# A change to a kernel

A Trainium2 kernel in raw Bass for eight cores. Each change is traced through the code before it is run; then its result is given, and at the end why.

## The inputs

From the reference program:

~~~python
kernel_name = 'mk_seq_preln_d1_jaxref_2048_41bc7e'
def setup_inputs(seed: int = 0):
    np.random.seed(seed)
    _w = jnp.asarray
    def _L0_attn_setup():
        import jax, jax.numpy as jnp
        import numpy as np
        B, S, DIM = (2, 2048, 2048)
        H, HD = (16, 128)
        WIN = 512
        ROPE_BASE = 10000.0
        INIT_STD = 0.02
        def _rope(x, cos, sin):
            x1 = x[..., 0::2]
            x2 = x[..., 1::2]
            c = cos[None, None]
            s = sin[None, None]
            r1 = x1 * c - x2 * s
            r2 = x1 * s + x2 * c
            return jnp.stack([r1, r2], axis=-1).reshape(x.shape)
        key = jax.random.key(seed)
        ks = jax.random.split(key, 5)
        x = jax.random.normal(ks[0], (B, S, DIM), dtype=jnp.float32)
        Wq = jax.random.normal(ks[1], (DIM, DIM), dtype=jnp.float32) * INIT_STD
        Wk = jax.random.normal(ks[2], (DIM, DIM), dtype=jnp.float32) * INIT_STD
        Wv = jax.random.normal(ks[3], (DIM, DIM), dtype=jnp.float32) * INIT_STD
        Wo = jax.random.normal(ks[4], (DIM, DIM), dtype=jnp.float32) * INIT_STD
        return {'x': x, 'Wq': Wq, 'Wk': Wk, 'Wv': Wv, 'Wo': Wo}
    _L0_attn_in = _L0_attn_setup()
    def _L0_ffn_setup():
        import jax, jax.numpy as jnp
        import numpy as np
        key = jax.random.key(seed)
        k1, k2, k3, k4, k5 = jax.random.split(key, 5)
        B, L, H, N = (2, 2048, 2048, 8192)
        x = jax.random.normal(k1, (B, L, H), dtype=jnp.float32)
        W0 = jax.random.normal(k2, (N, H), dtype=jnp.float32) * (1.0 / np.sqrt(H))
        bias0 = jax.random.normal(k3, (N,), dtype=jnp.float32) * 0.02
        W1 = jax.random.normal(k4, (H, N), dtype=jnp.float32) * (1.0 / np.sqrt(N))
        bias1 = jax.random.normal(k5, (H,), dtype=jnp.float32) * 0.02
        return {'x': x, 'W0': W0, 'bias0': bias0, 'W1': W1, 'bias1': bias1}
    _L0_ffn_in = _L0_ffn_setup()
    _d = {
        "L0_attn_x": _L0_attn_in["x"],
        "L0_attn_Wq": _L0_attn_in["Wq"],
        "L0_attn_Wk": _L0_attn_in["Wk"],
        "L0_attn_Wv": _L0_attn_in["Wv"],
        "L0_attn_Wo": _L0_attn_in["Wo"],
        "L0_ffn_W0": _L0_ffn_in["W0"],
        "L0_ffn_bias0": _L0_ffn_in["bias0"],
        "L0_ffn_W1": _L0_ffn_in["W1"],
        "L0_ffn_bias1": _L0_ffn_in["bias1"],
    }
    _x0 = _d["L0_attn_x"]
    _d["L0_attn_x"] = jax.random.normal(jax.random.fold_in(jax.random.key(seed), 1), (2, 8192, 2048), dtype=_x0.dtype)
    del _x0
    return _d
~~~

## The kernel

This version passes the check below. Parts that the changes do not touch are left out, as marked.

~~~python
import numpy as np
import ml_dtypes
from contextlib import ExitStack
import concourse.bass as bass
import concourse.mybir as mybir
from concourse.bass_utils import run_bass_kernel_spmd
F32 = mybir.dt.float32
F16 = mybir.dt.float16
BF16 = mybir.dt.bfloat16
AF = mybir.ActivationFunctionType
OP = mybir.AluOpType
AX = mybir.AxisListType
BF = ml_dtypes.bfloat16
B, S, D, H, HD, WIN = 2, 8192, 2048, 16, 128, 512
TOWN = 2048
CTX = TOWN + WIN
NI = D // 128
NT0 = CTX // 128
DFF = 8192
SCALE = float(HD) ** -0.5
NEGM = -1.0e9
EPS = 1e-5
DMA_SCRATCH = 8192
NPROJ = 224
NWO = 64
NQ = 4 * (NPROJ + NWO)
NSTEP = 256
NGRP = 64
NPAIR = 72
def item(i):
    u, r = divmod(i, 28)
    if r < 4:
        return u, 0, "kkvv"[r], r % 2
    b, r = divmod(r - 4, 6)
    return u, b + 1, "kkqqvv"[r], r % 2
def pair_of(i):
    u, r = divmod(i, 28)
    if r < 4:
        return 9 * u
    b, r = divmod(r - 4, 6)
    return 9 * u + 1 + 2 * b + r // 2
def step(s):
    u, r = divmod(s, 32)
    return u, 1 + r // 8, (r // 4) % 2, r % 4
def table(keys):
    t = {}
    for n, q in keys:
        t.setdefault(q, []).append(n)
    return t
S_KEY = [44 + (7 * s) // 2 + max(0, 16 - s // 4) for s in range(NSTEP)]
T_KEY = [k + 4 for k in S_KEY]
G_KEY = [T_KEY[4 * g + 3] + (14 if g < 56 else 8) for g in range(NGRP)]
V_KEY = [k + 4 for k in G_KEY]
PAIR_LAST = [i for i in range(NPROJ) if item(i)[2] != "v" and item(i)[3] == 1]
R_KEY = [4 * i + 7 for i in PAIR_LAST]
TR_KEY = ([-20, -15, -10, -5] + [4 * t for t in range(8)]
          + [32, 37, 42, 47, 52, 58, 64, 70])
def wq(t):
    return 4 * NPROJ + 16 * t
T_S = table(enumerate(S_KEY))
T_T = table(enumerate(T_KEY))
T_G = table(enumerate(G_KEY))
T_V = table(enumerate(V_KEY))
T_M = table((s, k + 1) for s, k in enumerate(S_KEY))
T_X = table((s, k + 2) for s, k in enumerate(S_KEY))
T_N = table((s, k + 3) for s, k in enumerate(S_KEY))
T_O = table((g, k + 2) for g, k in enumerate(V_KEY))
T_OST = table((g, k + 3) for g, k in enumerate(V_KEY))
T_EV = table((i, 4 * i + 4) for i in range(NPROJ))
T_RM = table(enumerate(R_KEY))
T_RA = table((r, k + 1) for r, k in enumerate(R_KEY))
T_TR = table(enumerate(TR_KEY))
T_TE = table((t, k + 2) for t, k in enumerate(TR_KEY))
T_ST = table((t, k - 5) for t, k in enumerate(TR_KEY))
T_NM = table((t, k - 4) for t, k in enumerate(TR_KEY))
T_LN = table((t, k - 3) for t, k in enumerate(TR_KEY))
T_YA = table((w, 4 * (NPROJ + w) + 4) for w in range(NWO))
T_YS = table((w, 4 * (NPROJ + w) + 5) for w in range(NWO))
T_NM2 = table((t, wq(t) + (22 if t < 15 else 18)) for t in range(16))
T_LN2 = table((t, wq(t) + (23 if t < 15 else 19)) for t in range(16))
T_YST = table((t, wq(t) + (20 if t < 15 else 18)) for t in range(16))
T_LST = table((t, wq(t) + (27 if t < 15 else 20)) for t in range(16))
T_XL = table((t, max(wq(t) - 28, 0 if t == 0 else 4 * NPROJ + 1))
             for t in range(16))
T_LL = table((t, max(wq(t) + 34, 4 * NPROJ + 70 + 4 * t)) for t in range(8))
T_TSUM = table((p, 4 * (NPROJ + 51) + 6 * p) for p in range(4))
T_W0S = table([(0, 4 * (NPROJ + 58))])
Q0, Q1 = -26, NQ + 32
F2U = []
def visits(op, group, p0, p1):
    F2U.extend((op, t, p0, p1 - p0) for t in group)
GA, GB = (0, 1, 2, 3), (4, 5, 6, 7)
for _op, (_g, _h) in enumerate(((GA, GB), (GB, GA))):
    _o = 32 * _op
    for (_a, _b), _v in zip(((0, 6), (6, 12), (12, 20), (20, 26)), range(4)):
# ... lines 96 to 99 left out
NPOS = 64
F2_FIRST = [min(u for u, (o, t, p, n) in enumerate(F2U) if p <= q < p + n)
            for q in range(NPOS)]
F2_LAST = [max(u for u, (o, t, p, n) in enumerate(F2U) if p <= q < p + n)
           for q in range(NPOS)]
F2_T0 = {(o, t): min(u for u, x in enumerate(F2U) if x[:2] == (o, t))
         for o in range(2) for t in range(8)}
F2_T1 = {(o, t): max(u for u, x in enumerate(F2U) if x[:2] == (o, t))
         for o in range(2) for t in range(8)}
F2_ORD = {x: n for n, x in enumerate(sorted(F2_T1, key=lambda x: F2_T1[x]))}
OUT_AT = {}
for _x in sorted(F2_T1, key=lambda x: F2_T1[x]):
# ... lines 112 to 115 left out
for _q in range(NW1, NPOS):
    _u = max(min(_u + 1, F2_FIRST[_q] - 4), F2_LAST[_q - NW1])
    W1_LOAD.setdefault(_u, []).append(_q)
    W1S_MID.setdefault(min(_u + 2, F2_FIRST[_q] - 1), []).append(_q)
Y_ADD, Y_NEXT = {}, {}
for _op in range(2):
    for _t in range(8):
        _vis = [u for u, x in enumerate(F2U) if x[:2] == (_op, _t)]
        _v = _t % 3
        Y_ADD.setdefault(_vis[_v] + 1, []).append((_op, _t))
        Y_NEXT[_op, _t] = _vis[_v + 1]
def build_nc():
    nc = bass.Bass("TRN2", target_bir_lowering=False,
                   dynamic_dma_scratch_size=DMA_SCRATCH)
    def dram_in(name, shape, dtype=F32):
        return nc.dram_tensor(name, shape, dtype, kind="ExternalInput").ap()
    def dram_tmp(name, shape, dtype):
        return nc.dram_tensor(name, shape, dtype, kind="Internal").ap()
    x_ctx = dram_in("x_ctx", [CTX, D])
    wqkv = dram_in("wqkv", [8 * 3 * 4 * 128, 1024])
    wo_l = dram_in("wo_l", [4 * 128, 8192])
    w0_l = dram_in("w0_l", [16 * 128, 8192])
    w1_l = dram_in("w1_l", [64 * 128, 2048])
    bias0_t = dram_in("bias0_t", [128, 64])
    bias1_r = dram_in("bias1_r", [1, D])
    cc_in = dram_in("cc", [128, CTX], F16)
    ss_in = dram_in("ss", [128, CTX], F16)
    mrow_in = dram_in("mrow", [1, 128], BF16)
    one_in = dram_in("one", [1, 32], BF16)
    idh_in = dram_in("idh", [128, 128], F16)
    mgt_in = dram_in("mgt", [128, 128], F16)
    mle_in = dram_in("mle", [128, 128], F16)
    pm_in = dram_in("pm", [128, 128], mybir.dt.uint8)
    o_sp = dram_tmp("o_sp", [4 * 128, 16 * 512], F16)
    y_sp = dram_tmp("y_sp", [TOWN, D], F32)
    l2_sp = dram_tmp("l2_sp", [TOWN, D], F16)
    g_sp = dram_tmp("g_sp", [8 * 128, 32 * 640], F16)
    out = nc.dram_tensor("out", [TOWN, D], F32, kind="ExternalOutput").ap()
    FB = (nc.sbuf_base + 31) // 32 * 32
    def at(name, shape, dt, off):
        return nc.alloc_sbuf_tensor_at(name, shape, dt, offset=FB + off)
    ln1T = [at(f"ln1T{b}", [128, 8192], F16, 16384 * b) for b in range(5)]
    wb = [[at(f"wb{j}{k}", [128, 4096], F16, 81920 + 24576 * j + 8192 * n)
           for n, k in enumerate("kvq")] for j in range(2)]
    xb = [at(f"xb{j}", [128, D], F32, 106496 + 8192 * j) for j in range(3)]
    kr = [at(f"kr{b}", [128, 1024], F16, 131072 + 2048 * b) for b in range(5)]
    vr = [at(f"vr{b}", [128, 1024], F16, 141312 + 2048 * b) for b in range(5)]
    qr = [at(f"qr{b}", [128, 1024], F16, 151552 + 2048 * b) for b in range(4)]
    ccs = at("ccs", [128, CTX], F16, 159744)
    sss = at("sss", [128, CTX], F16, 164864)
    pb = [at(f"pb{j}", [128, 512], F16, o) for j, o in enumerate(
        [169984 + 1024 * j for j in range(4)] + [188416, 189440]
        + [218112, 219136])]
    pt = [at(f"pt{j}", [128, 2048], F16, o)
          for j, o in enumerate((174080, 178176, 212992))]
    ptb = [at(f"ptb{j}", [128, 512], F16, o)
           for j, o in enumerate((182272, 183296, 217088))]
    ost = [at(f"ost{j}", [128, 512], F16, 184320 + 1024 * j) for j in range(4)]
    eb = [at(f"er{j}", [128, 1024], F16, 190464 + 2048 * j) for j in range(3)]
    es = [at(f"es{j}", [128, 1024], F16, 196608 + 2048 * j) for j in range(3)]
    lnb = [at(f"lnb{j}", [128, D], F16, 202752 + 4096 * j) for j in range(2)]
    wo = [at(f"wo{c}", [128, 8192], F16, 16384 * c) for c in range(4)]
    oT = [at("oT0", [128, 8192], F16, 81920), at("oT1", [128, 8192], F16, 114688)]
    yb = [at(f"yb{j}", [128, D], F32, o) for j, o in
          enumerate((98304, 106496, 65536, 73728))]
    xop = [at("xop0", [128, 7 * 4096], F16, 131072),
           at("xop1", [128, 7 * 4096], F16, 0)]
    w0r = [at(f"w0r{j}", [128, 16 * 512], F16, 81920 + 16384 * j)
           for j in range(3)]
    w0s = [at("w0s0", [128, 3 * 1024], F16, 196608),
           at("w0s1", [128, 3 * 1024], F16, 57344)]
    ts1 = at("ts1", [128, 512], F32, 212992)
    tac = at("tac", [128, 512], F32, 215040)
    tcc = at("tcc", [128, 512], F32, 217088)
    gst = [at("gst0", [128, 4 * 640], F16, 188416),
           at("gst1", [128, 4 * 640], F16, 202752)]
    b1t = at("b1t", [128, 1024], F32, 73728)
    aq = [at(f"aq{j}", [128, 8 * 640], F16, o)
          for j, o in enumerate((120832, 77824, 88064))]
    asum = [[at(f"as{j}{i}", [128, 1024], F16, 188416 + 4096 * j + 2048 * i)
             for i in range(2)] for j in range(2)]
    w1s = [at(f"w1s{j}", [128, 7 * 512], F16, o) for j, o in enumerate(
        [131072 + 7168 * j for j in range(8)] + [98304, 105472, 196608, 203776])]
    ebuf = [at(f"eb{j}", [128, 2048], F32, 8192 * (j - 1) if j else 112640)
            for j in range(8)]
    qa = [at(f"qa{j}", [128, 512], F32, 57344 + 2048 * j) for j in range(8)]
    u3t = [at(f"u3t{j}", [128, 512], F32, 212992 + 2048 * j) for j in range(2)]
    idh = at("idh_s", [128, 128], F16, 210944)
    mgt = at("mgt_s", [128, 128], F16, 211200)
    mle = at("mle_s", [128, 128], F16, 211456)
    pm = at("pm_s", [128, 128], mybir.dt.uint8, 211712)
    mrow = at("mrow_s", [1, 128], BF16, 211840)
    one = at("one_s", [1, 32], BF16, 212096)
    bias0_s = at("bias0_s", [128, 64], F32, 212160)
    stats = at("stats", [128, 48], F32, 212416)
    sm = at("sm", [128, 28], F32, 212608)
    aggr, rstd, nmr = sm[:, 0:4], sm[:, 4:6], sm[:, 6:8]
    rstdl, nmean, eps_t = sm[:, 8:10], sm[:, 10:12], sm[:, 12:13]
    sums, nmax, rec = sm[:, 16:20], sm[:, 20:24], sm[:, 24:28]
    ctx = ExitStack()
    with ctx:
        pk = ctx.enter_context(nc.psum_tensor("pk", [128, 3072], F32))
        ptr = [ctx.enter_context(nc.psum_tensor(f"ptr{j}", [128, 1024], F16))
               for j in range(2)]
        fs = {n: ctx.enter_context(nc.semaphore(n)) for n in (
            "sCst", "sRec", "sEps", "sTab", "sMsk", "sBn", "sAg", "sRs", "sNm", "sLn", "sTr",
            "sTe0", "sTe1", "sItem", "sEv", "sRm", "sRope", "sS", "sPc",
            "sMax", "sExp", "sNorm", "sG", "sPV", "sO", "sYe",
            "sXt", "sB0", "sW0S", "sF1P", "sF1E",
            "sF1A", "sGsum", "sGst0", "sGst1", "sAS", "sW1S", "sF2P",
            "sF2E", "sFork", "sB1L", "sFin")}
        def sems(name, n):
            return [ctx.enter_context(nc.semaphore(f"{name}{j}"))
                    for j in range(n)]
        sX, sXp = sems("sX", 3), sems("sXp", 3)
        sWK, sWV, sWQ = sems("sWK", 2), sems("sWV", 2), sems("sWQ", 2)
        sPT, sOst, sOT, sWo = sems("sPT", 8), sems("sOst", 4), sems("sOT", 4), sems("sWo", 4)
        sXw, sYs, sLs, sXd = sems("sXw", 4), sems("sYs", 4), sems("sLs", 2), sems("sXd", 2)
        sW0L, sW1L, sA = sems("sW0L", 3), sems("sW1L", NW1), sems("sA", 3)
        sY, sOut = sems("sY", 8), sems("sOut", 8)
        def sc_bank(s):
            return pk[:, (s % 2) * 512:(s % 2) * 512 + 512]
        def dg_part(s):
            return pk[:, 1024 + (s % 4) * 128:1024 + (s % 4) * 128 + 128]
        def pj_bank(i):
            c = (3, 5)[i % 2] * 512
            return pk[:, c:c + 512]
        pv_bank = pk[:, 2048:2560]
        def pe_transpose(tn, t, r):
            if r == 0:
                tn.wait_ge(fs["sLn"], t + 1)
                if t == 0:
                    tn.wait_ge(fs["sCst"], 16)
            if t >= 1:
                tn.wait_ge(fs["sTe1" if r else "sTe0"], t)
            ins = None
            for j in range(8):
                ins = tn.transpose(
                    ptr[r][:, j * 128:(j + 1) * 128],
                    lnb[t % 2][:, (8 * r + j) * 128:(8 * r + j + 1) * 128],
                    idh[:])
            ins.then_inc(fs["sTr"], 1)
        def pe_proj(tn, i, q):
            u, b, kind, half = item(i)
            w = wb[u % 2]["kvq".index(kind)]
            if q == 0:
                if i >= 2:
                    tn.wait_ge(fs["sEv"], i - 1)
# ... lines 264 to 312 left out
        def pe_scores(tn, s):
# ... lines 314 to 317 left out
            if s == 0:
                tn.wait_ge(fs["sMsk"], 5 * 16)
            if s >= 2:
                tn.wait_ge(fs["sExp"], s - 1)
# ... lines 322 to 343 left out
            if h == 0:
                tn.wait_ge(fs["sEv"], 28 * u + 6 * b + 4)
            ins = None
            for qc in range(4):
                for j in range(5):
                    kt = qc + j
                    v = vr[b - 1 + kt // 4]
                    c = (kt % 4) * 256 + h * 128
                    if j < 4:
                        p = pt[g % 3][:, qc * 512 + j * 128:
                                      qc * 512 + (j + 1) * 128]
                    else:
                        p = ptb[g % 3][:, qc * 128:(qc + 1) * 128]
                    ins = tn.matmul(pv_bank[:, qc * 128:(qc + 1) * 128],
                                    v[:, c:c + 128], p,
                                    start=(j == 0), stop=(j == 4))
            ins.then_inc(fs["sPV"], 1)
        def act_rstd(sc, n):
            j = n % 2
            sc.wait_ge(fs["sNm"], n + 1)
            sc.activation(rstdl[:, j:j + 1], aggr[:, 2 * j + 1:2 * j + 2],
                          AF.Ln, bias=eps_t).then_inc(fs["sRs"], 1)
            sc.wait_ge(fs["sRs"], 3 * n + 1)
            sc.activation(rstd[:, j:j + 1], rstdl[:, j:j + 1], AF.Exp,
                          scale=-0.5).then_inc(fs["sRs"], 1)
            sc.wait_ge(fs["sRs"], 3 * n + 2)
            sc.activation(nmr[:, j:j + 1], nmean[:, j:j + 1], AF.Identity,
                          scale=rstd[:, j:j + 1]).then_inc(fs["sRs"], 1)
            sc.wait_ge(fs["sRs"], 3 * n + 3)
        def act_norm(sc, t):
            act_rstd(sc, t)
            if t >= 2:
                sc.wait_ge(fs["sTr"], 2 * t - 2)
            sc.activation(lnb[t % 2][:], xb[t % 3][:], AF.Identity,
                          scale=rstd[:, t % 2:t % 2 + 1],
                          bias=nmr[:, t % 2:t % 2 + 1]).then_inc(fs["sLn"], 1)
        def ln1_dst(t, r):
            b, j = divmod(t, 4)
            return ln1T[b][:, :].rearrange("p (k c) -> p k c", k=16)[
                :, 8 * r:8 * r + 8, j * 128:(j + 1) * 128]
        def act_tevac(sc, t):
            sc.wait_ge(fs["sTr"], 2 * t + 2)
            sc.copy(ln1_dst(t, 1), ptr[1][:, :].rearrange(
                "p (k c) -> p k c", k=8)).then_inc(fs["sTe1"], 1)
        def act_item(sc, i):
            u, b, kind, half = item(i)
            sc.wait_ge(fs["sItem"], i + 1)
            if kind == "v":
                if u >= 1:
                    sc.wait_ge(fs["sPV"], 8 * (u - 1) + min(2 * b + 2, 8))
                dst = vr[b][:, half * 512:(half + 1) * 512]
                sc.copy(dst, pj_bank(i)).then_inc(fs["sEv"], 1)
            else:
                r = pair_of(i)
                if r >= 3:
                    sc.wait_ge(fs["sRope"], r - 2)
                dst = eb[r % 3][:, half * 512:(half + 1) * 512]
                sc.activation(dst, pj_bank(i), AF.Copy,
                              scale=SCALE if kind == "q" else 1.0
                              ).then_inc(fs["sEv"], 1)
        def act_exp(sc, s):
            sc.wait_ge(fs["sMax"], s + 1)
            if s >= 4:
                sc.wait_ge(fs["sNorm"], s - 3)
            if s >= 8:
                sc.wait_ge(sPT[s % 8], 16 * (s // 8))
            j = s % 4
            sc.activation(pb[s % 8][:], sc_bank(s), AF.Exp,
                          bias=nmax[:, j:j + 1], accum_out=sums[:, j:j + 1]
                          ).then_inc(fs["sExp"], 1)
        def act_out(sc, g):
            sc.wait_ge(fs["sPV"], g + 1)
            if g >= 4:
                sc.wait_ge(sOst[g % 4], 16 * (g // 4))
            sc.copy(ost[g % 4][:], pv_bank).then_inc(fs["sO"], 1)
        def act_norm2(sc, t):
            act_rstd(sc, NT0 + t)
            if t >= 2:
                sc.wait_ge(sLs[t % 2], 16 * (t // 2))
            sc.activation(lnb[t % 2][:], yb[t % 4][:], AF.Identity,
                          scale=rstd[:, t % 2:t % 2 + 1],
                          bias=nmr[:, t % 2:t % 2 + 1]).then_inc(fs["sLn"], 1)
        def dve_stats(v, n, k, src):
            if k == 0 and n >= 2:
                v.wait_ge(fs["sLn"], n - 1)
            c = (n % 2) * 24 + k * 6
            v.bn_stats(stats[:, c:c + 6], src).then_inc(fs["sBn"], 1)
        def dve_chain(v, n):
            j = n % 2
            v.wait_ge(fs["sBn"], 4 * n + 4)
            v.bn_aggr(aggr[:, 2 * j:2 * j + 2], stats[:, 24 * j:24 * j + 24]
                      ).then_inc(fs["sAg"], 1)
            v.wait_ge(fs["sAg"], n + 1)
            v.tensor_scalar(nmean[:, j:j + 1], aggr[:, 2 * j:2 * j + 1],
                            -1.0, None, OP.mult).then_inc(fs["sNm"], 1)
        def dve_tevac(v, t):
            v.wait_ge(fs["sTr"], 2 * t + 1)
            v.tensor_copy(ln1_dst(t, 0), ptr[0][:, :].rearrange(
                "p (k c) -> p k c", k=8)).then_inc(fs["sTe0"], 1)
        def rope_cols(r):
            u, n = divmod(r, 9)
            b = (n + 1) // 2
            return u, b, n > 0 and n % 2 == 0
        def dve_rope_mul(v, r):
            u, b, isq = rope_cols(r)
            v.wait_ge(fs["sEv"], PAIR_LAST[r] + 1)
            if r == 0:
                v.wait_ge(fs["sTab"], 32)
            e = eb[r % 3][:, :].rearrange("p (h c) -> p h c", h=2)
            w = es[r % 3][:, :].rearrange("p (h c) -> p h c", h=2)
            cb = ccs[:, b * 512:(b + 1) * 512].unsqueeze(1).broadcast_to(
                [128, 2, 512])
            sb = sss[:, b * 512:(b + 1) * 512].unsqueeze(1).broadcast_to(
                [128, 2, 512])
            v.tensor_tensor(w[0:64], e[64:128], sb[64:128], OP.mult
                            ).then_inc(fs["sRm"], 1)
            v.tensor_tensor(w[64:128], e[0:64], sb[0:64], OP.mult
                            ).then_inc(fs["sRm"], 1)
            v.wait_ge(fs["sRm"], 3 * r + 2)
            v.tensor_tensor(e, e, cb, OP.mult).then_inc(fs["sRm"], 1)
        def dve_rope_add(v, r):
            u, b, isq = rope_cols(r)
            v.wait_ge(fs["sRm"], 3 * r + 3)
            if u >= 1:
                n = 8 * b if isq else min(8 * b + 8, 32)
                v.wait_ge(fs["sS"], 32 * (u - 1) + n)
            dst = qr[b - 1] if isq else kr[b]
            v.tensor_tensor(dst[:], eb[r % 3][:], es[r % 3][:], OP.add
                            ).then_inc(fs["sRope"], 1)
        def dve_merge(v, s):
            v.wait_ge(fs["sS"], s + 1)
            bank = sc_bank(s)
            v.copy_predicated(bank[:, 0:128], pm[:], dg_part(s)
                              ).then_inc(fs["sPc"], 1)
        def dve_max(v, s):
            v.wait_ge(fs["sPc"], s + 1)
            v.tensor_reduce(nmax[:, s % 4:s % 4 + 1], sc_bank(s), AX.X, OP.max,
                            negate=True).then_inc(fs["sMax"], 1)
        def dve_pnorm(v, s):
            j = s % 4
            v.wait_ge(fs["sExp"], s + 1)
            v.reciprocal(rec[:, j:j + 1], sums[:, j:j + 1]
                         ).then_inc(fs["sRec"], 1)
            v.wait_ge(fs["sRec"], s + 1)
            v.tensor_scalar(pb[s % 8][:], pb[s % 8][:], rec[:, j:j + 1], None,
                            OP.mult).then_inc(fs["sNorm"], 1)
        def dve_tri(v, g):
            for s in range(4 * g, 4 * g + 4):
                v.wait_ge(sPT[s % 8], 16 * (s // 8 + 1))
            src = pt[g % 3][:, :].rearrange("p (q c) -> p q c", q=4)[:, :, 0:128]
            dst = ptb[g % 3][:, :].rearrange("p (q c) -> p q c", q=4)
            le = mle[:, :].unsqueeze(1).broadcast_to([128, 4, 128])
            gt = mgt[:, :].unsqueeze(1).broadcast_to([128, 4, 128])
            if g >= 3:
                v.wait_ge(fs["sPV"], g - 2)
            v.tensor_tensor(dst, src, le, OP.mult).then_inc(fs["sG"], 1)
            v.wait_ge(fs["sG"], 2 * g + 1)
            v.tensor_tensor(src, src, gt, OP.mult).then_inc(fs["sG"], 1)
        def dve_yadd(v, w):
            t, c = divmod(w, 4)
            v.wait_ge(fs["sItem"], NPROJ + w + 1)
            if c == 0:
                v.wait_ge(sXw[t % 4], 16 * (t // 4 + 1))
            y = yb[t % 4][:, c * 512:(c + 1) * 512]
            v.tensor_tensor(y, y, pj_bank(NPROJ + w), OP.add
                            ).then_inc(fs["sYe"], 1)
        def dve_ystat(v, w):
            t, c = divmod(w, 4)
            v.wait_ge(fs["sYe"], w + 1)
            dve_stats(v, NT0 + t, c, yb[t % 4][:, c * 512:(c + 1) * 512])
        def sp_ptrans(sp, s):
            g, qc = divmod(s, 4)
            sp.wait_ge(fs["sNorm"], s + 1)
            if qc == 0 and g >= 3:
                sp.wait_ge(fs["sPV"], g - 2)
            sp.dma_start_transpose(
                pt[g % 3][:, qc * 512:(qc + 1) * 512].rearrange(
                    "p (j c) -> p j c", j=4), pb[s % 8][:]
            ).then_inc(sPT[s % 8], 16)
        def sp_ostore(s, g):
            u, b, h, _ = step(4 * g)
            s.wait_ge(fs["sO"], g + 1)
            c = (2 * u + h) * 512
            s.dma_start(o_sp[(b - 1) * 128:b * 128, c:c + 512], ost[g % 4][:]
                        ).then_inc(sOst[g % 4], 16)
        def pool_oload(s, b, part):
            g = (48 if part == 0 else 56) + 2 * (b - 1)
            for gg in (g, g + 1):
                s.wait_ge(sOst[gg % 4], 16 * (gg // 4 + 1))
            if part == 0:
                s.wait_ge(fs["sItem"], (196, 224, 240, 256)[b - 1])
            c0, c1 = (0, 14 * 512) if part == 0 else (14 * 512, 8192)
            s.dma_start(oT[(b - 1) % 2][:, c0:c1],
                        o_sp[(b - 1) * 128:b * 128, c0:c1]
                        ).then_inc(sOT[2 * part + (b - 1) % 2], 16)
        def sp_xload(s, t):
            if t < 4:
                s.wait_ge(fs["sItem"], 196 if t == 0 else 224)
            else:
                s.wait_ge(sYs[t % 4], 16 * (t // 4))
                s.wait_ge(fs["sLn"], NT0 + t - 3)
            s.dma_start(yb[t % 4][:],
                        x_ctx[WIN + t * 128:WIN + (t + 1) * 128, :]
                        ).then_inc(sXw[t % 4], 16)
        def sp_ystore(s, t):
            s.wait_ge(fs["sYe"], 4 * t + 4)
            s.dma_start(y_sp[t * 128:(t + 1) * 128, :], yb[t % 4][:]
                        ).then_inc(sYs[t % 4], 16)
        def sp_l2store(s, t):
            s.wait_ge(fs["sLn"], NT0 + t + 1)
            s.dma_start(l2_sp[t * 128:(t + 1) * 128, :], lnb[t % 2][:]
                        ).then_inc(sLs[t % 2], 16)
        def load_l2(s, t):
            s.wait_ge(sLs[t % 2], 16 * (t // 2 + 1))
            for r in range(2):
                s.dma_start_transpose(
                    x_dst(t, r), l2_sp[t * 128:(t + 1) * 128,
                                       r * 1024:(r + 1) * 1024]
                ).then_inc(sXd[t // 8], 16)
        def bank(u, which):
            c = ((u % 2) * 3 + "XYZ".index(which)) * 512
            return pk[:, c:c + 512]
        def xblk(tp, blk):
            return xop[tp][:, blk * 4096:(blk + 1) * 4096]
        B11, B12, B21, B22, T1, T2, T4 = range(7)
        T3 = B12
        def w0raw(u, kh, nh):
            g = u // 2
            return w0r[g % 3][:, :].rearrange(
                "p (k n) -> p k n", n=512)[
                :, kh * 8:(kh + 1) * 8,
                (u % 2) * 256 + nh * 128:(u % 2) * 256 + (nh + 1) * 128]
        def w0sum(u, i):
            return w0s[u % 2][:, i * 1024:(i + 1) * 1024].rearrange(
                "p (k n) -> p k n", n=128)
        def gblk(u, blk):
            return gst[u % 2][:, :].rearrange(
                "p (i b c) -> p i b c", b=5, c=128)[:, :, blk, :]
# ... lines 582 to 584 left out
        def ablk(u, blk):
            nk = F2U[u][3]
            return aq[u % 3][:, 0:nk * 640].rearrange(
                "p (k b c) -> p k b c", b=5, c=128)[:, :, blk, :]
        def asblk(u, i):
            nk = F2U[u][3]
            return asum[u % 2][i][:, 0:nk * 128].rearrange(
                "p (k c) -> p k c", c=128)
        def alhs(u, blk, k):
            if blk >= S2:
                return asum[u % 2][blk - S2][:, k * 128:(k + 1) * 128]
            c = k * 640 + blk * 128
            return aq[u % 3][:, c:c + 128]
        def w1blk(pos, blk, n=1):
            return w1s[pos % NW1][:, blk * 512:(blk + n) * 512]
        def eacc(t8, i, n=1):
            return ebuf[t8][:, i * 512:(i + n) * 512]
# ... lines 602 to 605 left out
        def load_a(s, u):
            op, t8, p0, nk = F2U[u]
            st = p0 - 32 * op
            s.dma_start(aq[u % 3][:, 0:nk * 640].rearrange(
                "p (m c) -> p m c", c=640),
                gv[t8, :, st:st + nk, :]).then_inc(sA[u % 3], 16)
        def add_y(g, op, t8):
            g.dma_start(
                ebuf[t8][:, 0:2048].rearrange("p (h o) -> p h o", h=2),
                yv[t8 // 4, t8 % 4, :, :, op * 1024:(op + 1) * 1024],
                accum_op=OP.add).then_inc(sY[t8], 16)
        def load_b1(s, op):
            s.dma_start(b1t[:], bias1_r[0:1, op * 1024:(op + 1) * 1024
                                        ].partition_broadcast(128)
                        ).then_inc(fs["sB1L"], 16)
        def store_o(s, op, t8):
            s.wait_ge(fs["sFin"], 2 * (F2_ORD[op, t8] + 1))
            s.dma_start(
                ov[t8 // 4, t8 % 4, :, :, op * 1024:(op + 1) * 1024],
                ebuf[t8][:, 0:2048].rearrange("p (h o) -> p h o", h=2)
            ).then_inc(sOut[t8], 16)
        def load_w1(g, pos):
            g.dma_start(w1blk(pos, 0, 4), w1_l[pos * 128:(pos + 1) * 128, :]
                        ).then_inc(sW1L[pos % NW1], 16)
        def load_w0(g, gi, kq):
            n = gi % 16
            g.dma_start(w0r[gi % 3][:, kq * 4096:(kq + 1) * 4096],
                        w0_l[n * 128:(n + 1) * 128, kq * 4096:(kq + 1) * 4096]
                        ).then_inc(sW0L[gi % 3], 16)
        def f1_prod(tn, u, which, first, lhs, rhs_blk, last):
            tp = u // 32
            ins = None
            for k in range(8):
                ins = tn.matmul(
                    bank(u, which), lhs[:, k, :],
                    xblk(tp, rhs_blk)[:, k * 512:(k + 1) * 512],
                    start=(first and k == 0), stop=(k == 7),
                    skip_group_check=not first)
            ins.then_inc(fs["sF1P"], 1)
# ... lines 645 to 671 left out
        def f2_bank(u, which):
            if which == "V":
                return ptr[u % 2][:, :].bitcast(F32)
            return bank(u, which)
        def f2_prod(tn, u, which, first, lblk, bblk, last):
            op, t8, p0, nk = F2U[u]
            ins = None
            for k in range(nk):
                ins = tn.matmul(
                    f2_bank(u, which), alhs(u, lblk, k),
                    w1blk(p0 + k, bblk),
                    start=(first and k == 0), stop=(last and k == nk - 1),
                    skip_group_check=True)
            ins.then_inc(fs["sF2P"], 1)
        def f2_unit(tn, u):
# ... lines 687 to 691 left out
            else:
                tn.wait_ge(fs["sF1A"], 5 * (NU1 - 2 + u) + 2)
                tn.wait_ge(fs["sTe0"], NT0)
                tn.wait_ge(fs["sTe1"], NT0)
            f2_prod(tn, u, "X", True, A11, B11, False)
            f2_prod(tn, u, "V", True, S1, T1, True)
# ... lines 698 to 720 left out
        def f1_gelu(sc, u, blk_, src, n):
            sc.activation(gblk(u, blk_),
                          src.rearrange("p (i c) -> p i c", c=128),
                          AF.Gelu, bias=bias0_s[:, n:n + 1]
                          ).then_inc(fs["sF1A"], 1)
        def x_dst(t, r):
            tp, tt = divmod(t, 8)
            b = (B11, B12, B21, B22)[2 * r + tt // 4]
            c = (tt % 4) * 128
            return xblk(tp, b).rearrange(
                "p (k s) -> p k s", k=8)[:, :, c:c + 128]
# ... lines 732 to 750 left out
        def f1_gsum(v, u):
            v.wait_ge(fs["sF1A"], 5 * u + 5)
            v.tensor_add(gblk(u, S1), gblk(u, A21), gblk(u, A22)
                         ).then_inc(fs["sGsum"], 1)
            v.tensor_sub(gblk(u, S3), gblk(u, A11), gblk(u, A21)
                         ).then_inc(fs["sGsum"], 1)
        def f2_asum(v, u):
            v.wait_ge(sA[u % 3], 16 * (u // 3 + 1))
            v.tensor_sub(asblk(u, 0), ablk(u, S1), ablk(u, A11)
                         ).then_inc(fs["sAS"], 1)
            v.wait_ge(fs["sAS"], 2 * u + 1)
            v.tensor_sub(asblk(u, 1), ablk(u, A12), asblk(u, 0)
                         ).then_inc(fs["sAS"], 1)
# ... lines 764 to 808 left out
                v.wait_ge(fs["sB1L"], 16 * (op + 1))
            else:
                v.tensor_add(q, q, f2_bank(u, "V")).then_inc(fs["sF2E"], 1)
                if u == Y_NEXT[op, t8]:
                    v.wait_ge(sY[t8], 16 * (op + 1))
            for pos in W1S_MID.get(u, ()):
                f2_wsum(v, pos)
            for pe, acc, bk in ((4, C11, "X"), (5, C22, "U3"), (6, C12, "Y"),
                                (7, C21, "Z")):
                c = eacc(t8, acc)
                if bk == "U3":
                    v.wait_ge(fs["sFork"], 3 * u + 3)
                    src = u3t[u % 2][:]
                else:
                    v.wait_ge(fs["sF2P"], n + pe)
                    src = f2_bank(u, bk)
                if first:
                    h = 512 * (acc % 2)
                    v.tensor_add(c, b1t[:, h:h + 512], src
                                 ).then_inc(fs["sF2E"], 1)
                else:
                    v.tensor_add(c, c, src).then_inc(fs["sF2E"], 1)
                if bk == "X" and u + 1 < NU2:
                    f2_asum(v, u + 1)
            if last:
                v.wait_ge(fs["sF2E"], 5 * u + 5)
                for acc in (C12, C22):
                    c = eacc(t8, acc)
                    v.tensor_add(c, c, q).then_inc(fs["sFin"], 1)
        with nc.Block() as blk:
            @blk.sync
            def _(s):
                s.dma_start(idh[:], idh_in).then_inc(fs["sCst"], 16)
                for t in range(3):
                    s.dma_start(xb[t][:], x_ctx[t * 128:(t + 1) * 128, :]
                                ).then_inc(sX[t], 16)
                s.dma_start(ccs[:], cc_in).then_inc(fs["sTab"], 16)
                s.dma_start(sss[:], ss_in).then_inc(fs["sTab"], 16)
                s.dma_start(pm[:], pm_in).then_inc(fs["sMsk"], 16)
                s.dma_start(mgt[:], mgt_in).then_inc(fs["sMsk"], 16)
                s.dma_start(mle[:], mle_in).then_inc(fs["sMsk"], 16)
                s.dma_start(mrow[:], mrow_in).then_inc(fs["sMsk"], 16)
                s.dma_start(one[:], one_in).then_inc(fs["sMsk"], 16)
                s.dma_start(bias0_s[:], bias0_t).then_inc(fs["sB0"], 16)
                for q in range(Q0, Q1):
                    for n in T_T.get(q, ()):
                        sp_ptrans(s, n)
                    for g in T_OST.get(q, ()):
                        sp_ostore(s, g)
                    for t in T_XL.get(q, ()):
                        sp_xload(s, t)
                    for t in T_YST.get(q, ()):
                        sp_ystore(s, t)
                    for t in T_LST.get(q, ()):
                        sp_l2store(s, t)
                    for t in T_LL.get(q, ()):
                        if t == 0:
                            s.wait_ge(fs["sRope"], NPAIR)
                            s.wait_ge(fs["sPV"], NGRP)
                        load_l2(s, t)
                s.wait_ge(fs["sYe"], NWO)
                for u in range(NU1):
                    tp, m = divmod(u, 32)
                    if 1 <= u < 9:
                        load_l2(s, 7 + u)
                    s.wait_ge(fs["sGsum"], 2 * (u + 1))
                    s.dma_start(
                        gv[4 * tp:4 * tp + 4, :, m, :].rearrange("i p c -> p i c"),
                        gst[u % 2][:, :].rearrange("p (i c) -> p i c", i=4)
                    ).then_inc(fs["sGst0" if u % 2 == 0 else "sGst1"], 16)
                    if u == 61:
                        s.wait_ge(fs["sGst0"], 16 * 28)
                        s.wait_ge(fs["sGst1"], 16 * 28)
                        s.wait_ge(fs["sF1P"], 7 * 60)
                        s.wait_ge(fs["sW0S"], 4 * 60)
                        load_a(s, 0)
                    if u == 62:
                        s.wait_ge(fs["sF1P"], 7 * 62)
                        s.wait_ge(fs["sW0S"], 4 * 62)
                        load_a(s, 1)
                        load_a(s, 2)
                        s.wait_ge(fs["sGst0"], 16 * 32)
                        load_b1(s, 0)
                s.wait_ge(fs["sGst0"], 16 * 32)
                s.wait_ge(fs["sGst1"], 16 * 32)
                for u in range(NU2 - 3):
                    s.wait_ge(fs["sF2P"], 7 * (u + 1))
                    load_a(s, u + 3)
                    if u == 10:
                        s.wait_ge(fs["sF2E"], 5 * 8)
                        load_b1(s, 1)
                for t8 in range(8):
                    s.wait_ge(sOut[t8], 32)
            @blk.gpsimd
            def _(g):
                def load_w(u, k, sm):
                    for kg in range(4):
                        n = ((u * 3 + "kvq".index(k)) * 4 + kg) * 128
                        g.dma_start(
                            wb[u % 2]["kvq".index(k)][
                                :, kg * 1024:(kg + 1) * 1024],
                            wqkv[n:n + 128, :]).then_inc(sm[u % 2], 16)
                def load_x(t):
                    g.wait_ge(fs["sLn"], t - 2)
                    g.dma_start(xb[t % 3][:], x_ctx[t * 128:(t + 1) * 128, :]
                                ).then_inc(sXp[t % 3], 16)
                load_w(0, "k", sWK)
                load_w(0, "v", sWV)
                for t in range(3, NT0):
                    load_x(t)
                    if t == 5:
                        load_w(0, "q", sWQ)
                g.wait_ge(fs["sLn"], NT0)
                for u in range(1, 8):
                    if u >= 2:
                        g.wait_ge(fs["sItem"], 28 * (u - 1))
                    load_w(u, "k", sWK)
                    load_w(u, "v", sWV)
                    load_w(u, "q", sWQ)
                pool_oload(g, 1, 0)
                for c in range(4):
                    g.wait_ge(fs["sItem"], 200 + 6 * c)
                    g.dma_start(wo[c][:], wo_l[c * 128:(c + 1) * 128, :]
                                ).then_inc(sWo[c], 16)
                    if c == 2:
                        pool_oload(g, 1, 1)
                for b in range(2, 5):
                    pool_oload(g, b, 0)
                    pool_oload(g, b, 1)
                g.wait_ge(fs["sItem"], NPROJ + 48)
                load_w0(g, 0, 0)
                load_w0(g, 0, 1)
                g.wait_ge(fs["sLn"], NT0 + 13)
                g.wait_ge(sYs[0], 64)
                load_w0(g, 1, 0)
                g.wait_ge(fs["sLn"], NT0 + 14)
                g.wait_ge(sYs[1], 64)
                load_w0(g, 1, 1)
                g.wait_ge(fs["sItem"], NPROJ + NWO)
                load_w0(g, 2, 0)
                load_w0(g, 2, 1)
                for gi in range(3, 32):
                    g.wait_ge(fs["sF1P"], 7 * 2 * (gi - 2))
                    g.wait_ge(fs["sW0S"], 4 * 2 * (gi - 2))
# ... lines 953 to 974 left out
            def _(tn):
                for q in range(Q0, NQ):
                    for t in T_TR.get(q, ()):
                        pe_transpose(tn, t, 0)
                        pe_transpose(tn, t, 1)
                    if 0 <= q < 4 * NPROJ:
                        pe_proj(tn, q // 4, q % 4)
                    elif q >= 4 * NPROJ:
                        pe_wo(tn, q // 4 - NPROJ, q % 4)
                    for s in T_S.get(q, ()):
                        pe_scores(tn, s)
                    for g in T_V.get(q, ()):
                        pe_pv(tn, g)
                for u in range(NU1):
                    f1_unit(tn, u)
                for u in range(NU2):
                    f2_unit(tn, u)
            @blk.scalar
            def _(sc):
                sc.wait_ge(fs["sEps"], 1)
                for q in range(Q0, Q1):
                    for t in T_LN.get(q, ()):
                        act_norm(sc, t)
                    for t in T_TE.get(q, ()):
                        act_tevac(sc, t)
                    for i in T_EV.get(q, ()):
                        act_item(sc, i)
                    for s in T_X.get(q, ()):
                        act_exp(sc, s)
                    for g in T_O.get(q, ()):
                        act_out(sc, g)
                    for t in T_LN2.get(q, ()):
                        act_norm2(sc, t)
                sc.wait_ge(fs["sB0"], 16)
                for u in range(NU1):
                    m = u % 32
                    if u >= 1:
                        sc.wait_ge(fs["sF1A"], 5 * u)
                    sc.wait_ge(fs["sF1P"], 7 * u + 1)
                    sc.copy(ts1[:], bank(u, "X")).then_inc(fs["sF1A"], 1)
                    if u == 1:
                        sc.wait_ge(sLs[0], 16 * 8)
                        sc.wait_ge(sLs[1], 16 * 8)
                    if u >= 2:
                        sc.wait_ge(fs["sGst0" if u % 2 == 0 else "sGst1"],
                                   16 * (u // 2))
                    sc.wait_ge(fs["sF1P"], 7 * u + 4)
                    f1_gelu(sc, u, A11, bank(u, "X"), 2 * m)
                    sc.wait_ge(fs["sF1E"], 5 * u + 3)
                    f1_gelu(sc, u, A22, tcc[:], 2 * m + 1)
                    sc.wait_ge(fs["sF1E"], 5 * u + 4)
                    f1_gelu(sc, u, A12, tac[:], 2 * m + 1)
                    sc.wait_ge(fs["sF1E"], 5 * u + 5)
                    f1_gelu(sc, u, A21, ts1[:], 2 * m)
                for u in range(NU2):
                    f2_forks(sc, u)
                    for op, t8 in OUT_AT.get(u, ()):
                        store_o(sc, op, t8)
            @blk.vector
            def _(v):
                v.memset(eps_t, EPS).then_inc(fs["sEps"], 1)
                for q in range(Q0, Q1):
                    for t in T_TE.get(q, ()):
                        dve_tevac(v, t)
                    for t in T_ST.get(q, ()):
                        if t < 3:
                            v.wait_ge(sX[t], 16)
                        else:
                            v.wait_ge(sXp[t % 3], 16 * (t // 3))
                        for k in range(4):
                            dve_stats(v, t, k, xb[t % 3][:, k * 512:(k + 1) * 512])
                    for t in T_NM.get(q, ()):
                        dve_chain(v, t)
                    for s in T_M.get(q, ()):
                        dve_merge(v, s)
                        dve_max(v, s)
                    for s in T_N.get(q, ()):
                        dve_pnorm(v, s)
                    for r in T_RM.get(q, ()):
                        dve_rope_mul(v, r)
                    for r in T_RA.get(q, ()):
                        dve_rope_add(v, r)
                    for g in T_G.get(q, ()):
                        dve_tri(v, g)
                    for w in T_YA.get(q, ()):
                        dve_yadd(v, w)
                    for w in T_YS.get(q, ()):
                        dve_ystat(v, w)
                    for t in T_NM2.get(q, ()):
                        dve_chain(v, NT0 + t)
                    for part in T_TSUM.get(q, ()):
                        if part == 0:
                            for j in range(4):
                                v.wait_ge(sOst[j], 16 * 16)
                        x_tsum(v, 0, part)
                    if q in T_W0S:
                        f1_wsum(v, 0, 0)
                        f1_wsum(v, 0, 1)
                v.wait_ge(fs["sItem"], NPROJ + NWO)
                for u in range(NU1):
                    if u + 1 < NU1:
                        f1_wsum(v, u + 1, 0)
                    v.wait_ge(fs["sF1P"], 7 * u + 2)
                    v.wait_ge(fs["sF1A"], 5 * u + 1)
# ... lines 1079 to 1108 left out
def _host_prep(inputs):
# ... lines 1110 to 1121 left out
    def unit_cols(wt):
        return wt.reshape(4, 4, 128, 8, 256).transpose(3, 0, 2, 1, 4).reshape(
            8, 4, 128, 1024)
# ... lines 1125 to 1143 left out
    def per_core_inputs(core):
# ... lines 1145 to 1152 left out
        xc = np.ascontiguousarray(xc)
        pos = np.maximum(np.arange(r0, r0 + CTX), 0).astype(np.float32)
        inv = (1.0 / (10000.0 ** (np.arange(0, HD, 2, dtype=np.float32) / HD))
               ).astype(np.float32)
# ... lines 1157 to 1161 left out
        mrow = np.full((1, 128), NEGM if q == 0 else 0.0, np.float32).astype(BF)
        return dict(x_ctx=xc, wqkv=wqkv, wo_l=wo_l, w0_l=w0_l, w1_l=w1_l,
                    bias0_t=bias0_t, bias1_r=bias1_r,
                    cc=np.ascontiguousarray(cc), ss=np.ascontiguousarray(ss),
                    mrow=mrow, one=one, idh=idh, mgt=mgt, mle=mle, pm=pm)
    return [per_core_inputs(c) for c in range(8)]
def kernel(**inputs):
    in_maps = _host_prep(inputs)
    nc = build_nc()
    res = run_bass_kernel_spmd(nc, in_maps, core_ids=list(range(8)))
    x = np.asarray(inputs["L0_attn_x"])
    full = np.empty((B, S, D), dtype=np.float32)
    for c in range(8):
        b, q = c // 4, c % 4
        full[b, q * TOWN:(q + 1) * TOWN, :] = res.results[c]["out"]
    return full
~~~

## The check

Each version is built for the chip and then run in the instruction-level simulator with its race detector on. The run must end, and the outputs must be finite and agree with the reference within bounds. A version can fail by a data race, a semaphore race, a deadlock, NaN or inf, wrong values, a read of memory that it has not written, or a refusal by the build. The simulator fills memory that was never written with NaN and refuses most reads of bytes that still belong to an earlier tile.

## Change 1, to the kernel above

~~~diff
--- before.py
+++ after.py
@@ -53,8 +53,12 @@
 V_KEY = [k + 4 for k in G_KEY]
 PAIR_LAST = [i for i in range(NPROJ) if item(i)[2] != "v" and item(i)[3] == 1]
 R_KEY = [4 * i + 7 for i in PAIR_LAST]
-TR_KEY = ([-20, -15, -10, -5] + [4 * t for t in range(8)]
-          + [32, 37, 42, 47, 52, 58, 64, 70])
+TR_KEY = [-20, -15, -10, -5, 5, 8, 11, 14,
+          25, 29, 33, 37, 42, 46, 50, 54, 58, 62, 66, 70]
+XB = [t % 4 for t in range(12)] + [t % 3 for t in range(8)]
+XB_USE = [XB[:t].count(XB[t]) for t in range(NT0)]
+XB_PREV = [max([p for p in range(t) if XB[p] == XB[t]], default=-1)
+           for t in range(NT0)]
 def wq(t):
     return 4 * NPROJ + 16 * t
 T_S = table(enumerate(S_KEY))
@@ -157,7 +161,8 @@
     ln1T = [at(f"ln1T{b}", [128, 8192], F16, 16384 * b) for b in range(5)]
     wb = [[at(f"wb{j}{k}", [128, 4096], F16, 81920 + 24576 * j + 8192 * n)
            for n, k in enumerate("kvq")] for j in range(2)]
-    xb = [at(f"xb{j}", [128, D], F32, 106496 + 8192 * j) for j in range(3)]
+    xb = [at(f"xb{j}", [128, D], F32, o)
+          for j, o in enumerate((106496, 114688, 122880, 174080))]
     kr = [at(f"kr{b}", [128, 1024], F16, 131072 + 2048 * b) for b in range(5)]
     vr = [at(f"vr{b}", [128, 1024], F16, 141312 + 2048 * b) for b in range(5)]
     qr = [at(f"qr{b}", [128, 1024], F16, 151552 + 2048 * b) for b in range(4)]
@@ -227,7 +232,7 @@
         def sems(name, n):
             return [ctx.enter_context(nc.semaphore(f"{name}{j}"))
                     for j in range(n)]
-        sX, sXp = sems("sX", 3), sems("sXp", 3)
+        sX, sXp = sems("sX", 4), sems("sXp", 4)
         sWK, sWV, sWQ = sems("sWK", 2), sems("sWV", 2), sems("sWQ", 2)
         sPT, sOst, sOT, sWo = sems("sPT", 8), sems("sOst", 4), sems("sOT", 4), sems("sWo", 4)
         sXw, sYs, sLs, sXd = sems("sXw", 4), sems("sYs", 4), sems("sLs", 2), sems("sXd", 2)
@@ -374,7 +379,7 @@
             act_rstd(sc, t)
             if t >= 2:
                 sc.wait_ge(fs["sTr"], 2 * t - 2)
-            sc.activation(lnb[t % 2][:], xb[t % 3][:], AF.Identity,
+            sc.activation(lnb[t % 2][:], xb[XB[t]][:], AF.Identity,
                           scale=rstd[:, t % 2:t % 2 + 1],
                           bias=nmr[:, t % 2:t % 2 + 1]).then_inc(fs["sLn"], 1)
         def ln1_dst(t, r):
@@ -449,6 +454,8 @@
             v.wait_ge(fs["sEv"], PAIR_LAST[r] + 1)
             if r == 0:
                 v.wait_ge(fs["sTab"], 32)
+            if r == 3:
+                v.wait_ge(fs["sTab"], 64)
             e = eb[r % 3][:, :].rearrange("p (h c) -> p h c", h=2)
             w = es[r % 3][:, :].rearrange("p (h c) -> p h c", h=2)
             cb = ccs[:, b * 512:(b + 1) * 512].unsqueeze(1).broadcast_to(
@@ -516,6 +523,8 @@
             sp.wait_ge(fs["sNorm"], s + 1)
             if qc == 0 and g >= 3:
                 sp.wait_ge(fs["sPV"], g - 2)
+            if s == 0:
+                sp.wait_ge(fs["sLn"], 12)
             sp.dma_start_transpose(
                 pt[g % 3][:, qc * 512:(qc + 1) * 512].rearrange(
                     "p (j c) -> p j c", j=4), pb[s % 8][:]
@@ -839,17 +848,25 @@
             @blk.sync
             def _(s):
                 s.dma_start(idh[:], idh_in).then_inc(fs["sCst"], 16)
-                for t in range(3):
+                for t in range(4):
                     s.dma_start(xb[t][:], x_ctx[t * 128:(t + 1) * 128, :]
                                 ).then_inc(sX[t], 16)
-                s.dma_start(ccs[:], cc_in).then_inc(fs["sTab"], 16)
-                s.dma_start(sss[:], ss_in).then_inc(fs["sTab"], 16)
+                s.wait_ge(sX[2], 16)
+                s.dma_start(ccs[:, 0:1024], cc_in[:, 0:1024]
+                            ).then_inc(fs["sTab"], 16)
+                s.dma_start(sss[:, 0:1024], ss_in[:, 0:1024]
+                            ).then_inc(fs["sTab"], 16)
                 s.dma_start(pm[:], pm_in).then_inc(fs["sMsk"], 16)
                 s.dma_start(mgt[:], mgt_in).then_inc(fs["sMsk"], 16)
                 s.dma_start(mle[:], mle_in).then_inc(fs["sMsk"], 16)
                 s.dma_start(mrow[:], mrow_in).then_inc(fs["sMsk"], 16)
                 s.dma_start(one[:], one_in).then_inc(fs["sMsk"], 16)
                 s.dma_start(bias0_s[:], bias0_t).then_inc(fs["sB0"], 16)
+                s.wait_ge(sXp[3], 16)
+                s.dma_start(ccs[:, 1024:CTX], cc_in[:, 1024:CTX]
+                            ).then_inc(fs["sTab"], 16)
+                s.dma_start(sss[:, 1024:CTX], ss_in[:, 1024:CTX]
+                            ).then_inc(fs["sTab"], 16)
                 for q in range(Q0, Q1):
                     for n in T_T.get(q, ()):
                         sp_ptrans(s, n)
@@ -909,14 +926,15 @@
                                 :, kg * 1024:(kg + 1) * 1024],
                             wqkv[n:n + 128, :]).then_inc(sm[u % 2], 16)
                 def load_x(t):
-                    g.wait_ge(fs["sLn"], t - 2)
-                    g.dma_start(xb[t % 3][:], x_ctx[t * 128:(t + 1) * 128, :]
-                                ).then_inc(sXp[t % 3], 16)
+                    g.wait_ge(fs["sLn"], XB_PREV[t] + 1)
+                    g.dma_start(xb[XB[t]][:], x_ctx[t * 128:(t + 1) * 128, :]
+                                ).then_inc(sXp[XB[t]], 16)
                 load_w(0, "k", sWK)
+                g.wait_ge(sX[2], 16)
                 load_w(0, "v", sWV)
-                for t in range(3, NT0):
+                for t in range(4, NT0):
                     load_x(t)
-                    if t == 5:
+                    if t == 7:
                         load_w(0, "q", sWQ)
                 g.wait_ge(fs["sLn"], NT0)
                 for u in range(1, 8):
@@ -1037,12 +1055,12 @@
                     for t in T_TE.get(q, ()):
                         dve_tevac(v, t)
                     for t in T_ST.get(q, ()):
-                        if t < 3:
+                        if t < 4:
                             v.wait_ge(sX[t], 16)
                         else:
-                            v.wait_ge(sXp[t % 3], 16 * (t // 3))
+                            v.wait_ge(sXp[XB[t]], 16 * XB_USE[t])
                         for k in range(4):
-                            dve_stats(v, t, k, xb[t % 3][:, k * 512:(k + 1) * 512])
+                            dve_stats(v, t, k, xb[XB[t]][:, k * 512:(k + 1) * 512])
                     for t in T_NM.get(q, ()):
                         dve_chain(v, t)
                     for s in T_M.get(q, ()):
~~~

### Trace

1. Hunks in order.
 - `TR_KEY` gets new keys. `XB`, `XB_USE` and `XB_PREV` are new tables over 20 tiles.
 - `xb` grows to four buffers: three at the old offsets 106496, 114688 and 122880, and `xb[3]` at 174080.
 - `sX` and `sXp` grow from 3 to 4 semaphores each.
 - `act_norm` reads `xb[XB[t]]`.
 - `dve_rope_mul` gains `sTab >= 64` at r == 3.
 - `sp_ptrans` gains `sLn >= 12` at s == 0.
 - The sync prologue loads four x tiles, waits on `sX[2]`, loads columns 0:1024 of both tables, then the masks and bias0, waits on `sXp[3]`, and loads columns 1024:CTX. All four table loads increment `sTab`.
 - The gpsimd prologue uses the new `load_x`, waits on `sX[2]`, starts its x loop at 4, and moves the "q" weight load to t == 7.
 - DVE statistics use `XB` and `XB_USE`.

2. Does the new key order feed the projections in time? Block 0 (tiles 0 to 3) has keys -20 to -5, before q = 0. Items 4 to 9 use block 1 from q = 16. Tiles 4 to 7 transpose at 5, 8, 11, 14, and their evacuation is at 7, 10, 13, 16. Block 2 starts at q = 40 with tiles 8 to 11 at 25 to 37. Block 3 starts at q = 64 with keys 42 to 54. Block 4 starts at q = 88 with keys 58 to 70. In each case the PE issues the transposes before the items. The wait in `pe_proj` for the evacuation is in a left-out line.

3. Can the tight gap of 3 deadlock? For t = 7:
 - DVE statistics are at q = 9 and wait for `sLn >= 6`, which is norm 5 at ACT key 5.
 - ACT norm 7 at key 11 waits for `sTr >= 12`, reached by the tile 5 transposes at PE key 8.
 - Those wait for `sTe0` and `sTe1 >= 5`, from the tile 4 evacuation at key 7 on both engines.
 - PE item 2 at q = 8 waits for `sEv >= 1`, from ACT key 4.

 Every need has a smaller key. For t = 4, norm at key 2 waits for `sTr >= 6`, from tile 2 at -10. For t = 19, norm at 67 waits for `sTr >= 36`, from tile 17 at 62. No cycle appears.

4. x buffer rotation. `XB` is 0,1,2,3 three times, then 0,1,2,0,1,2,0,1.
 - t = 4: `XB_PREV` 0, so `load_x` waits for `sLn >= 1`. `XB_USE` is 1, so DVE waits for `sXp[0] >= 16`.
 - t = 7: previous 3, `sLn >= 4`, `sXp[3] >= 16`.
 - t = 11: previous 7, `sLn >= 8`, `sXp[3] >= 32`.
 - t = 12: previous 8, use 3, `sXp[0] >= 48`.
 - t = 15: previous 12, use 4, `sXp[0] >= 64`.
 - t = 19: previous 16, use 5 on `sXp[1]` (tiles 4-series 5, 9, 13, 16, 19 are five loads), 80.

 Each load waits for the norm of the buffer's previous tile, and that norm followed its statistics through `sNm`. So two loads on one `sXp` are never in flight together. This closes.

5. Does `xb[3]` overlap live data? It spans 174080 to 182272, exactly `pt[0]` and `pt[1]` (4096 bytes each); `ptb[0]` starts at 182272. The last user is t = 11, and tile 12 goes to buffer 0. The first write of `pt` is `sp_ptrans(0)`, after `sp.wait_ge(fs["sLn"], 12)`. `pt[1]` is written by s = 4 on the same sync stream, issued after that wait. Norm 11 is at key 34 and s = 0 has key 64, so the wait is met. Space does not grow.

6. Can the prologue waits hang? Sync and gpsimd wait on `sX[2]`, incremented by a load issued with no wait on their part. Sync then waits for `sXp[3] >= 16`, from gpsimd's t = 7 load, which needs `sLn >= 4`. Norm 3 needs idh, x tiles and PE, DVE and ACT steps only, all issued before that wait. The gpsimd "k" and "v" loads precede it and need only `sX[2]`. The "q" weights follow t = 7; the first q item is 6, at q = 24. No hang. Semaphores total about 122 against the 256 in the hardware, of which some are reserved.

7. Which table columns does each rope read? r = 0 has b = 0 (0:512), r = 1 and 2 have b = 1 (512:1024), r = 3 has b = 2 (1024:1536). So the split at 1024 matches `if r == 3: v.wait_ge(fs["sTab"], 64)`. The count 64 is all four loads and is unambiguous.

8. Is `sTab >= 32` at r == 0 still unambiguous? Increments: ccs low 16, sss low 16, ccs high 16, sss high 16, all on one semaphore. Before the change only two loads used it, so 32 meant all. Now 32 is a partial count. It is safe only if the high loads cannot add before the low loads finish, or before the wait has passed.

 Between the pairs, the only wait sync has is `s.wait_ge(sXp[3], 16)`. That comes from gpsimd's load of tile 7, whose chain is `sLn >= 4`, norms 0 to 3, `sX`, idh. Nothing in it waits on `sTab` or reads the tables. It therefore does not establish that ccs low or sss low has landed.

9. Might the wait itself precede the high loads? DVE issues the r == 0 wait at q = R_KEY[0] = 4*1+7 = 11. Statistics for t = 7 run at q = 9 and wait for the same `sXp[3] >= 16`. So when DVE reaches `sTab >= 32`, the condition that releases the high loads already holds. The high loads can be in flight at that wait.

10. Does one sync queue order the four? The Trainium skill's page "DMA: Bandwidth & Descriptors" says completion is not FIFO per issuing engine, and that two DMAs in flight sharing one semaphore can let a wait pass on the later one's early engine completions. So 32 may be composed, for example, of ccs low 16 with increments from ccs high, while some engines of sss low are still pending. The wait can be met by different increments. The consequence is a DVE read of `sss[:, 0:512]` in r = 0 unordered with its load; r = 1 and 2 have no `sTab` wait of their own.

11. Remaining places. `sMsk >= 80` is still all five loads. `sXp[3] >= 16` on sync can only be met first by tile 7, since tile 11 is issued after `sLn >= 8`. The column-slice DMAs have matching widths on both sides (1024 and 1536) and stay inside CTX = 2560.

12. Weighing. Buffer rotation, the `pt` overlay, the keys and progress all close. The one open place is the reuse of `sTab` for two unordered pairs of loads with a threshold of 32. In time the low halves probably land long before tile 7 does, so values would likely be right. A race detector that goes by ordering, however, should report the semaphore ambiguity, with the table read's data race as its companion. The forecast is a semaphore race on `sTab` at the first rope multiply.

Verdict before the run: it fails with a semaphore race (chance of passing: 17 in 100).

### Result

The version failed with a semaphore race.

~~~text
SemaphoreRace: DVE (I-23036) waits for semaphore $103 sTab >= 32, which can be met by SP (I-178) (incremented it to 16), SP (I-179) (incremented it to 32) and also by SP (I-187) (incremented it to 48), SP (I-188) (incremented it to 64): on hardware the wait may pass after either.
~~~

## Trying a fix

Steps 8 to 10 found it: I-178 and I-179 are the low-column loads, I-187 and I-188 the high ones, while DVE waits for `sTab >= 32`. One SP wait for 32 before the high loads orders their increments after the counted ones, without another semaphore.

~~~diff
--- before.py
+++ after.py
@@ -864,4 +864,5 @@
                 s.dma_start(bias0_s[:], bias0_t).then_inc(fs["sB0"], 16)
                 s.wait_ge(sXp[3], 16)
+                s.wait_ge(fs["sTab"], 32)
                 s.dma_start(ccs[:, 1024:CTX], cc_in[:, 1024:CTX]
                             ).then_inc(fs["sTab"], 16)
~~~

SP's new wait can be met only by the low loads, because SP has not yet issued the others. The high increments then follow both counted ones, so 32 at r == 0 and 64 at r == 3 are exact. The wait needs only loads already issued, so no deadlock arises. No space or semaphore is added. The remaining risk is a hidden second fault: the `pt` overlay, the `sXp` counts or left-out projection waits, the first two of which close on recount. Chance of passing: 88 in 100.

The patched version passed the check.

The run confirms that the patched version passes; it was not run on a chip. The patch cures the fault: the high loads, and what SP issues after them, now follow the landing of both low ones. Given up is only the freedom for the two pairs to be in flight together; a separate semaphore for the high pair would keep it. The rotation, the overlay and the new keys stay, none of them tested alone.

## Why change 1 failed

The message names the fault: other increments than the two meant can meet the wait. For DMA loads like these, whose landing the waiter does not already know of, an increment that a wait does not count is safe only when it is ordered after the wait, or after the increments that the wait counts. The high loads were ordered after neither. Before the change only two loads incremented `sTab`, so the wait at `r == 0` asked for the full total.

A chip is exposed too. The Trainium skill's DMA page says that completion is not FIFO per issuing engine and that another DMA's early engine completions can fill a count. A stale part of `sss` could be read. The long gap between the pairs makes that unlikely, but nothing bounds it; not run.

The trace in hindsight. The forecast was right. Steps 8 to 10 decided it, and they hold.

Recounted: the first rope wait is at 4*1+7 = 11, tile 7's statistics are at 14-5 = 9, tile 19 is the fifth pool load on `sXp[1]` (80), and `pt[0]` and `pt[1]` end at 182272.

The result settles that the pairs counted as unordered. The data race on `sss` named as a companion does not appear in the message. The patched version keeps the rotation, the overlay and the new keys, so the check has no complaint there. Step 2's use of the evacuation wait rested on left-out lines of `pe_proj`.

To carry over. When a load is split and the late parts increment the semaphore of the early parts, check every threshold below the new total. The late increments should be ordered after the increments that the threshold counts, or after the wait on it; where neither holds, add such an ordering, raise the threshold to the new total, or give the late part its own semaphore.
